# A change to a kernel

A Trainium2 kernel in raw Bass. Each change is traced through the code before it is run; then its result is given, and at the end why.

## The inputs

From the reference program:

~~~python
kernel_name = 'mk_sandwich_d1_jaxref_r8_cf1b76'
~~~

The reference program's inputs, by name, type and shape:

~~~text
L0_attn_x: float32 [16, 256, 256]
L0_attn_W_Q: float32 [16, 256, 128]
L0_attn_W_K: float32 [16, 256, 128]
L0_attn_W_V: float32 [16, 256, 128]
L0_attn_W_O: float32 [16, 128, 256]
L0_attn_b_Q: float32 [16, 128]
L0_attn_b_K: float32 [16, 128]
L0_attn_b_V: float32 [16, 128]
L0_attn_b_O: float32 [256]
L0_ffn_gate_W_packed: int32 [2048, 128]
L0_ffn_gate_scales: float32 [2048, 8]
L0_ffn_up_W_packed: int32 [2048, 128]
L0_ffn_up_scales: float32 [2048, 8]
L0_ffn_down_W_packed: int32 [256, 1024]
L0_ffn_down_scales: float32 [256, 64]
~~~

## The kernel

This version passes the check below. Parts that the changes do not touch are left out, as marked.

~~~python
import concourse.bass as bass
from concourse import mybir
from contextlib import ExitStack
F32 = mybir.dt.float32
F32R = mybir.dt.float32r
I32 = mybir.dt.int32
F16 = mybir.dt.float16
ALU = mybir.AluOpType
ACT = mybir.ActivationFunctionType
P = 128
D = 256
KT = D // P
HEADS = 16
E = 128
SEQ = 256
CHUNK = 512
TT = CHUNK // P
TOKENS = 16 * SEQ
NCH = TOKENS // CHUNK
HG = 4
EPS = 1e-5
MASKED = -100000.0 * float(E) ** 0.5
SCALE = float(E) ** -0.5
MLP = 2048
NT = MLP // P
BLK = 32
PIECES = 3 * NT
GELU_C = 0.7978845608028654
GELU_A = 0.044715
def both(a, b, h):
    return (a, h), (b, h if a == "q" else h + 1)
PAIRS = [both("q", "k", 0), both("q", "k", 1), both("v", "v", 0), both("v", "v", 2),
# ... lines 33 to 38 left out
FIRST_PAIRS = 6
def piece_of_step(n):
    c, j = n // HEADS, n % HEADS
    if c and j in W4_SLOTS:
        piece = (c - 1) * len(W4_SLOTS) + W4_SLOTS.index(j)
        return piece if piece < PIECES else None
    return None
def w4_place(unit):
    q, r = unit // 3, unit % 3
    return 4 * q + 2 * r if r < 2 else 2 * NT + 2 * q
def pairs_of_step(n):
    first = FIRST_PAIRS + 2 * n
    return range(first, min(first + 2, len(PAIRS)))
RAW = 2
FB, UB = 3, 3
W4_SLOTS = [1, 3, 5, 7, 9, 11, 13, 15]
X1_ROOTS, NEXT_ROOTS = 9, 13
class Tally:
    def __init__(self, sem, value=0):
        self.sem, self.value = sem, value
    def add(self, ins, by=1):
        ins.then_inc(self.sem, by)
        self.value += by
        return self.value
def split_count(kind, h):
    return 1 + [(kind, h) in pair for pair in PAIRS].index(True)
STEPS_ALL = NCH * HEADS
def step_plan(n):
    last = STEPS_ALL - 1
# ... lines 68 to 78 left out
    if n % HEADS == HEADS - 2:
        plan += [("xT", 0)]
    if n > 2:
        plan += [("out", n - 3)]
    if n % HEADS == HEADS - 2:
        plan += [("xT", 1)]
    if n > 1:
        plan += [("z", n - 2)]
    plan += [("pT", n - 1), ("scores", n + 1)]
    return plan + values if n % HG == 1 else plan
STEPS = [(n, kind, m) for n in range(STEPS_ALL + 1) for kind, m in step_plan(n)]
def vector_steps():
    for n in range(STEPS_ALL + 1):
        plan = step_plan(n)
        if n > 1 and ("scores", n + 1) in plan:
            plan.remove(("z", n - 2))
            plan.insert(plan.index(("scores", n + 1)) + 1, ("z", n - 2))
        yield from ((n, kind, m) for kind, m in plan)
FULLS = ("q", "k", "v", "z", "xT")
LAST_Z = ("z", STEPS_ALL - 1)
def whole(kind, m):
    return kind == "v" and m % 2 == 1
def full_key(n, kind, m):
    if kind == "xT":
        return (kind, n // HEADS + 1, m)
    if kind == "v":
        return (kind, n // HG, m)
    return (kind, m)
def full_places():
    place = {("xT", 0, 0): 0, ("xT", 0, 1): 1, ("q", 0): 2, ("k", 0): 3}
    gates, late, at = {}, [], len(place)
    for n, kind, m in STEPS:
        if kind == "gu" and m < 2:
            gates[m] = at
            at += 1
        elif kind in FULLS:
            key = full_key(n, kind, m)
            if kind == "z" and n == STEPS_ALL:
                at = place["z", m - 1] + FB
            if whole(kind, m):
                late.append(at)
            place[key] = at
            at += 1
    return place, gates, late
PLACE, GATES, LATE = full_places()
ORDER = {place: i for i, place in enumerate(sorted(PLACE.values()))}
SPLITS = {place: i for i, place in enumerate(sorted(set(PLACE.values()) - set(LATE)))}
COPIES = {place: i for i, place in enumerate(LATE)}
def bank_of(key):
    return PLACE[key] % FB
def nth(key):
    return ORDER[PLACE[key]] + 1
def split(key):
    return SPLITS[PLACE[key]] + 1
def copied(key):
    return COPIES[PLACE[key]] + 1
class Memory:
    def __init__(self, nc, ctx):
        def sb(name, shape, dt=F32):
            return ctx.enter_context(nc.sbuf_tensor(name, shape, dt))
        self.ident = sb("ident", [P, P])
        self.power = sb("power", [P, TT])
        self.stream = sb("stream", [P, TT, D])
# ... lines 142 to 148 left out
        self.x_in = sb("x_in", [P, TT, D])
# ... lines 150 to 183 left out
        self.first_raw = [self.raw[:, 0], self.raw[:, 1],
                          *(self.x_res[:, 2 * i:2 * i + 2, :] for i in range(2)),
                          *(p[:].rearrange("p a u b j -> p (a u b j)")[:, 0:2 * D].rearrange(
                              "p (a d) -> p a d", a=2) for p in self.back)]
        self.given = self.stream[:].rearrange("p (h a) d -> p h (a d)", h=2)
        places = [raw, backs[:].rearrange("p n a u b j -> p (n a u b j)")[:, 0:TT * D]]
        self.given_turned = [v.rearrange("p (a t h j) -> p a t h j", t=TT, h=2, j=BLK)
                             for v in places]
        def bank(name, shape):
            return ctx.enter_context(nc.psum_tensor(name, shape, F32))
# ... lines 194 to 199 left out
    def w4_at(self, part, piece):
        if piece < 2 * HEADS:
            return self.wqk_p[part][:].rearrange("p h m k e -> p (h m) k e")[:, piece:]
        return self.wv_p[part][:, piece - 2 * HEADS:]
    def raw_of(self, n):
        return self.first_raw[n] if n < FIRST_PAIRS else self.raw[:, n % RAW]
    def parts_of(self, pair):
        (kind, h), _ = pair
        if kind == "q":
            return [p[:, h].rearrange("p m k e -> p m (k e)") for p in self.wqk_p]
        if kind == "v":
            return [p[:, h:h + 2].rearrange("p h k e -> p h (k e)") for p in self.wv_p]
        return [p[:, h:h + 2] for p in self.wo_p]
class Signals:
    def __init__(self, nc, ctx):
        def sem(name):
            return ctx.enter_context(nc.semaphore(name))
# ... lines 217 to 224 left out
        self.w4 = sem("w4_dequantised")
        self.w4_hi = sem("w4_hi")
        self.w4_lo = sem("w4_lo")
        self.w4_stored = sem("w4_stored")
        self.w4_all = [sem(f"w4_loaded{q}") for q in range(NT // 2)]
        self.first_x = [sem(f"first_x_loaded{t}") for t in range(TT)]
        self.first_xn = sem("first_xn_ready")
        self.first_xT = sem("first_half_xT_ready")
        self.first_hi = sem("first_half_xT_hi")
        self.x = sem("x_loaded")
        self.xres = sem("x_res_loaded")
        self.res_used = sem("residual_added")
        self.stored = sem("x1_stored")
        self.given = sem("given_turned")
        self.given_sent = sem("turned_given_stored")
        self.given_back = sem("turned_given_back")
        self.var = sem("variance_ready")
        self.rstd = sem("rstd_ready")
        self.xn = sem("xn_ready")
        self.full = sem("full_ready")
        self.hi = sem("full_hi")
        self.lo = sem("full_lo")
        self.late = sem("v_late_copied")
        self.scores = sem("scores_ready")
        self.masked = sem("masked_ready")
# ... lines 250 to 260 left out
        self.pool = sem("pool_chain")
        self.xT = sem("x1nT_ready")
        self.xT_hi = sem("x1nT_hi")
        self.xT_lo = sem("x1nT_lo")
# ... lines 265 to 268 left out
        self.tanh = sem("tanh_ready")
        self.inter = sem("inter_ready")
        self.iT_hi = sem("inter_hi")
        self.iT_lo = sem("inter_lo")
        self.down = sem("down_ready")
        self.down_used = sem("down_evacuated")
        self.last_down = sem("last_down_ready")
        self.last_y = sem("last_y_ready")
        self.y = sem("y_ready")
        self.yres = sem("y_res_loaded")
        self.y_stored = sem("y_stored")
def x1_norm(c):
    return 2 * c + 2
def next_norm(c):
    return 2 * c + 3
def y_norm(c):
    return 2 * NCH + 2 * c + (2 if c < NCH else 1)
def y_next_norm(c):
    return 2 * NCH + 2 * c + 3
def mlp_plan(c, j):
    ahead = [("gu", j + 2)] if c < NCH - 1 or j + 2 < NT else []
    if c == 0 and j < 3:
        ahead = [("gu", 4)] if j == 0 else []
    if c == NCH - 1 and j >= NT - 4:
        ahead = [("gu", NT - 2), ("gu", NT - 1)] if j == NT - 4 else []
    if j == NT - 3:
        return ahead + ([("xT", 0)] if c < NCH - 1 else []) + [("down", j)]
    if j == NT - 2:
        return [("down", j)] + ahead
    return ahead + [("down", j)]
MLP_STEPS = [(c, j, kind, m) for c in range(NCH) for j in range(NT) for kind, m in mlp_plan(c, j)]
def slot(n):
    c, m = n // NT, n % NT
    if c == 0 and m < 4:
        return m % 2
    if c == 0:
        return (m - 2) % 3 if m < NT - 2 else m - NT + 3
    if n == NCH * NT - 1:
        return 0
    return 1 if m == NT - 1 else m % 3
def before_in_slot(n):
    return next((i for i in range(n - 1, -1, -1) if slot(i) == slot(n)), None)
def load_program(sp, mem, s, x_v, w_pairs, biases, words_v, scales_v, w4_v, x1_v, turned_v, given_v, out_v):
    half = TT // 2
    def chunk(view, c):
        return view[:, c * TT:(c + 1) * TT, :]
    def part_of(view, c, i):
        return view[:, c * TT + i * half:c * TT + (i + 1) * half, :]
    def load_w4(unit):
        q, r = unit // 3, unit % 3
        if r < 2:
            sp.wait_ge(s.full, nth(("k", (NCH - 1) * HEADS + 2 * q + r)))
        else:
            sp.wait_ge(s.full, nth(("v", (NCH - 1) * (HEADS // HG) + (2 * q + 1) // HG, TT - 1)))
        sp.wait_ge(s.w4_stored, 32 * PIECES)
        at = w4_place(unit)
        for part in range(2):
            sp.dma_start(mem.w4_at(part, at)[:, 0:2].bitcast(F32),
                         w4_v[part][:, 2 * unit:2 * unit + 2]).then_inc(s.w4_all[q], 16)
    def load_pair(n):
        if n < FIRST_PAIRS:
            sp.dma_start(mem.raw_of(n), w_pairs[n]).then_inc(s.first_w[n], 16)
        else:
            sp.wait_ge(s.w_split, n - RAW + 1 if n >= FIRST_PAIRS + RAW else RAW)
            sp.dma_start(mem.raw_of(n), w_pairs[n]).then_inc(s.w[n % RAW], 16)
    def next_x(c, i):
        if c:
            sp.wait_ge(s.xn, c)
        else:
            sp.wait_ge(s.first_xn, TT)
        if c == NCH - 1:
            sp.wait_ge(s.stored, 32 * (NCH - 2))
        src = part_of(x_v, c + 1, i) if c < NCH - 1 else part_of(x1_v, 0, i)
        sp.dma_start(mem.x_in[:, i * half:(i + 1) * half], src).then_inc(s.x, 16)
    def store_x1(c, i):
        sp.wait_ge(s.res_used, (c - 1) * 2 + i + 1)
        sp.dma_start(part_of(x1_v, c - 1, i),
                     mem.stream[:, i * half:(i + 1) * half]).then_inc(s.stored, 16)
    def load_res(c, i):
        if c:
            sp.wait_ge(s.res_used, c * 2)
        sp.dma_start(mem.x_res[:, i * half:(i + 1) * half], part_of(x_v, c, i)).then_inc(s.xres, 16)
    def w4_load(n):
        if n:
            sp.wait_ge(s.w4, n)
        sp.dma_start(mem.words[:], words_v[:, n * P:(n + 1) * P]).then_inc(s.words, 16)
        sp.dma_start(mem.scale[:], scales_v[:, n * P:(n + 1) * P].unsqueeze(1).broadcast_to(
            [P // 16, 16, P])).then_inc(s.words, 16)
    def w4_store(n):
        sp.wait_ge(s.w4_lo, n + 1)
        for part, src in enumerate((mem.w4_hi[:].bitcast(F32), mem.w4[:])):
            sp.dma_start(w4_v[part][:, n:n + 1], src.unsqueeze(1)).then_inc(s.w4_stored, 16)
    def send(n):
        i = n % 2
        sp.wait_ge(s.turned, 2 * n + 2)
        if n >= 2:
            sp.wait_ge(s.back, 64 * (n - 1))
        sp.dma_start(turned_v[i].rearrange("a i k c -> (a i) k c"),
                     mem.turned[:].rearrange("p k u b j -> p k (u b j)")).then_inc(s.sent, 16)
    def fetch(n):
        i = n % 2
        if n >= 2:
            sp.wait_ge(s.full, nth(("z", n - 2)))
        sp.wait_ge(s.sent, 16 * (n + 1))
        for k in range(4):
            sp.dma_start(mem.back[i][32 * k:32 * k + 32].rearrange("p a u b j -> p a (u b j)"),
                         turned_v[i][:, :, k].rearrange("a i c -> i a c")).then_inc(s.back, 16)
    def turn_given(n):
        view = mem.given_turned[0 if n < NCH - 1 else 1]
        sp.wait_ge(s.given, 2 * n + 2)
        if n:
            sp.wait_ge(s.given_back, 64 * n)
        sp.dma_start(given_v.rearrange("k i a c -> (k i) a c"),
                     view.rearrange("p a t h j -> p a (t h j)")).then_inc(s.given_sent, 16)
        sp.wait_ge(s.given_sent, 16 * (n + 1))
        for a in range(4):
            sp.dma_start(view[32 * a:32 * a + 32].rearrange("p k t h j -> p k (t h j)"),
                         given_v[:, :, a].rearrange("k i c -> i k c")).then_inc(s.given_back, 16)
    for t in range(TT):
        sp.dma_start(mem.x_in[:, t:t + 1], x_v[:, t:t + 1, :]).then_inc(s.first_x[t], 16)
    for n in range(FIRST_PAIRS):
        load_pair(n)
        if n == 1:
            bq, bk, bv, bo = biases
            for dst, src in ((mem.bias_q, bq), (mem.bias_k, bk), (mem.bias_v, bv)):
                sp.dma_start(dst[:], src[:, :]).then_inc(s.bias, 16)
            for i in range(2):
                sp.dma_start(mem.bias_o[:, i:i + 1], bo[i * P:(i + 1) * P].unsqueeze(1)).then_inc(s.bias, 16)
    for n in pairs_of_step(0):
        load_pair(n)
    for n in range(STEPS_ALL):
        c, j = n // HEADS, n % HEADS
        send(n)
        for pair in pairs_of_step(n + 1):
            load_pair(pair)
        fetch(n)
        if c and j == 5:
            turn_given(c - 1)
        if n == HEADS - 1:
            w4_load(0)
        done = piece_of_step(n - 1) if n else None
        if done is not None:
            w4_store(done)
            if done + 1 < PIECES:
                w4_load(done + 1)
        if j in (3, 5):
            next_x(c, (j - 3) // 2)
        elif c and j in (11, 13):
            store_x1(c, (j - 11) // 2)
        elif j == 15:
            load_res(c, 0)
            if c == NCH - 1:
                load_res(c, 1)
        elif c and j == 1:
            load_res(c - 1, 1)
        if c == NCH - 1 and j % HG == 1:
            for unit in (j // 2, j // 2 + 1):
                load_w4(unit)
    for unit in range(HEADS // 2, HEADS - 2):
        load_w4(unit)
    def finish_y(c):
        sp.wait_ge(s.y, c + 1)
        dst = chunk(out_v, c - 1) if c else chunk(x1_v, NCH - 1)
        sp.dma_start(dst, mem.stream[:]).then_inc(s.y_stored, 16)
        sp.dma_start(mem.x_res[:], chunk(x1_v, c)).then_inc(s.yres, 16)
    sp.wait_ge(s.stored, 32 * (NCH - 1))
    for c in range(NCH):
        if c == NCH - 2:
            sp.wait_ge(s.y_stored, 16)
        if c < NCH - 1:
            if c:
                sp.wait_ge(s.xT, c * KT)
            else:
                sp.wait_ge(s.xn, NCH)
            sp.dma_start(mem.x_in[:], chunk(x1_v, c + 1)).then_inc(s.x, 16)
        if c == 0:
            for unit in range(HEADS - 2, PIECES // 2):
                load_w4(unit)
        if c == NCH - 1:
            sp.wait_ge(s.y_stored, 16)
        turn_given(NCH - 1 + c)
        finish_y(c)
    for i in range(2):
        sp.wait_ge(s.last_y, i + 1)
        sp.dma_start(part_of(out_v, NCH - 1, i),
                     mem.stream[:, i * half:(i + 1) * half]).then_inc(s.y_stored, 16)
    sp.wait_ge(s.y_stored, 16 * NCH + 32)
def scalar_program(act, mem, s):
    def full(n, dst, bank, bias=None):
        act.wait_ge(s.full, n)
        if bias is None:
            return act.activation(dst, bank, ACT.Copy)
        return act.activation(dst, bank, ACT.Identity, bias=bias)
    def queries(n, i, bank, bias):
        by_half = bank.rearrange("p (b r e) -> p b r e", r=2, e=P)
        full(n, mem.qT[i][0][:], by_half[:, :, 1, :], bias)
        act.activation(mem.q_early[i][:], by_half[:, :, 0, :], ACT.Identity,
                       bias=bias).then_inc(s.hi, 1)
    def keys(n, i, bank, bias):
        by_half = bank.rearrange("p (b r e) -> p b r e", r=2, e=P)
        full(n, mem.kT[i][0][:], bank, bias)
        act.activation(mem.k_early[i][:], by_half[:, :, 0, :], ACT.Identity,
                       bias=bias).then_inc(s.hi, 1)
    def exps(u, i, b):
        act.wait_ge(s.masked, u + 1)
        pr, nmax, sums = mem.probs[b], mem.nmax[i][b], mem.sums[i][:, 2 * b:2 * b + 2]
        act.activation(pr[:, 0:P], pr[:, 0:P], ACT.Exp, bias=nmax[:, 0:1],
                       scale=-1.0, accum_out=sums[:, 0:1])
        act.activation(pr[:, P:384], pr[:, P:384], ACT.Exp, bias=nmax[:, 1:2],
                       scale=-1.0, accum_out=sums[:, 1:2]).then_inc(s.exp, 1)
    def w4_hi(n):
        act.wait_ge(s.w4, n + 1)
        if n:
            act.wait_ge(s.w4_stored, n * 32)
        act.activation(mem.w4_hi[:], mem.w4[:], ACT.Copy).then_inc(s.w4_hi, 1)
    def square(n, j):
        act.wait_ge(s.gate, n + 1)
        act.activation(mem.th[j % 2], mem.gbank[slot(n)][:], ACT.Square).then_inc(s.sq, 1)
    def tanh(n, j):
        act.wait_ge(s.arg, n + 1)
        act.activation(mem.th[j % 2], mem.th[j % 2], ACT.Tanh,
                       scale=GELU_C * GELU_A).then_inc(s.tanh, 1)
    def inter_hi(n, j):
        act.wait_ge(s.inter, n + 1)
        act.activation(mem.iT[j % 4][0], mem.act_v[j % 2], ACT.Copy).then_inc(s.iT_hi, 1)
    def weights_hi(n):
        if n < FIRST_PAIRS:
            act.wait_ge(s.first_w[n], 16)
        else:
            act.wait_ge(s.w[n % RAW], 16 * ((n - FIRST_PAIRS) // RAW + 1))
        act.activation(mem.parts_of(PAIRS[n])[0], mem.raw_of(n), ACT.Copy).then_inc(s.w_hi, 1)
    weights_hi(0)
    act.wait_ge(s.first_xT, 1)
    for kt in range(KT):
        act.activation(mem.xnT[0][:, kt, 0:SEQ], mem.ubank[kt][:, 0:SEQ],
                       ACT.Copy).then_inc(s.first_hi, 1)
    weights_hi(1)
    for kt in range(KT):
        key = ("xT", 0, kt)
        full(nth(key), mem.xnT[0][:, kt, SEQ:], mem.fbank[bank_of(key)][:, 0:SEQ]).then_inc(s.hi, 1)
    for n in range(2, FIRST_PAIRS):
        weights_hi(n)
    act.wait_ge(s.bias, 80)
    queries(nth(("q", 0)), 0, mem.fbank[bank_of(("q", 0))][:], mem.bias_q[:, 0:1])
    keys(nth(("k", 0)), 0, mem.fbank[bank_of(("k", 0))][:], mem.bias_k[:, 0:1])
    for n, kind, m in STEPS:
        c, j, h = n // HEADS, n % HEADS, m % HEADS
        if kind in FULLS:
            key = full_key(n, kind, m)
            count, bank = nth(key), mem.fbank[bank_of(key)][:]
            if kind == "q":
                queries(count, h % 2, bank, mem.bias_q[:, h:h + 1])
# ... lines 521 to 527 left out
            elif whole(kind, m):
                full(count, mem.v_late[:, m // 2, :], bank).then_inc(s.late, 1)
            elif kind == "v":
                full(count, mem.v[0][:, m // 2, :], bank).then_inc(s.hi, 1)
            elif kind == "z":
                full(count, mem.zT[0][:], bank, mem.bias_v[:, h:h + 1]).then_inc(s.hi, 1)
            else:
                full(count, mem.xnT[0][:, m, :], bank).then_inc(s.hi, 1)
        elif kind == "pT":
            act.wait_ge(s.back, 64 * (m + 1))
            act.activation(mem.pT[0][:].rearrange("p u b (a j) -> p (u b) a j", j=32),
                           mem.back[m % 2][:, :, 0:2].rearrange("p a u b j -> p (u b) a j"),
                           ACT.Copy).then_inc(s.pT_hi, 1)
        elif kind == "scores":
            for b in range(2):
                exps(2 * m + b, h % 2, b)
        elif kind == "out" and h == HEADS - 1:
            act.wait_ge(s.out, m // HEADS + 1)
            for i in range(2):
                last = act.activation(mem.given[:, i], mem.columns[i], ACT.Identity,
                                      bias=mem.bias_o[:, i:i + 1])
            last.then_inc(s.out_used, 1)
        elif kind == "gu":
            square(m, m)
            if m:
                inter_hi(m - 1, m - 1)
            tanh(m, m)
    act.wait_ge(s.w4_stored, PIECES * 32)
    act.wait_ge(s.words, PIECES * 32)
    for c, j, kind, m in MLP_STEPS:
        n = c * NT + m
        if kind == "xT":
            for kt in range(KT):
                act.wait_ge(s.xT, c * KT + kt + 1)
                act.activation(mem.xnT[0][:, kt, :], (mem.gbank, mem.hbank)[kt][0][:],
                               ACT.Copy).then_inc(s.xT_hi, 1)
        elif kind == "gu":
            square(n, m)
            inter_hi(n - 1, m - 1)
            tanh(n, m)
        elif m == NT - 1 and c == NCH - 1:
            inter_hi(n, m)
        elif m == NT - 1:
# ... lines 571 to 575 left out
def tensor_program(nc, pe, mem, s):
    def three(out, a, b, start, stop, skip=False):
        nc.tensor.matmul(out, a[0], b[0], start=start, stop=False, skip_group_check=skip)
        nc.tensor.matmul(out, a[0], b[1], start=False, stop=False, skip_group_check=skip)
        return nc.tensor.matmul(out, a[1], b[0], start=False, stop=stop, skip_group_check=skip)
    def bank_free(place):
        before = place - FB
        if before in COPIES:
            pe.wait_ge(s.late, COPIES[before] + 1)
        elif before >= 0:
            pe.wait_ge(s.lo, SPLITS[before] + 1)
    def project(bank, h, which):
        for kt in range(KT):
            last = three(bank[:], [p[:, h, which, kt, :] for p in mem.wqk_p],
                         [p[:, kt, :] for p in mem.xnT], kt == 0, kt == KT - 1)
        last.then_inc(s.full, 1)
    def transpose_x(src, kt, bank):
        for t in range(TT):
            last = nc.tensor.transpose(bank[:, t * P:(t + 1) * P], src[:, t, kt:D:KT], mem.ident[:])
        return last
    def scores(u, i, b):
        bank, o = mem.ubank[u % UB], b * SEQ
        nc.tensor.matmul(bank[:, 0:P], mem.q_early[i][:, b, :], mem.k_early[i][:, b, :],
                         start=True, stop=True)
        three(bank[:, P:384], [p[:, b, :] for p in mem.qT[i]],
              [p[:, o:o + SEQ] for p in mem.kT[i]], True, True).then_inc(s.scores, 1)
    def gate_up(n):
        i = n % NT
        if n < NT and i % 2 == 0:
            pe.wait_ge(s.w4_all[i // 2], 96)
        for up, banks in ((0, mem.gbank), (1, mem.hbank)):
            for kt in range(KT):
                piece = w4_place(3 * (i // 2) + i % 2) + up
                last = three(banks[slot(n)][:], [mem.w4_at(p, piece)[:, 0, kt, :] for p in range(2)],
                             [p[:, kt, :] for p in mem.xnT], kt == 0, kt == KT - 1)
            last.then_inc(s.up if up else s.gate, 1)
    pe.wait_ge(s.const, 3)
    for t in range(TT):
        pe.wait_ge(s.first_xn, t + 1)
        for kt in range(KT):
            bank = mem.ubank[kt] if t < 2 else mem.fbank[bank_of(("xT", 0, kt))]
            last = nc.tensor.transpose(bank[:, t % 2 * P:(t % 2 + 1) * P],
                                       mem.stream[:, t, kt:D:KT], mem.ident[:])
            if t == TT - 1:
                last.then_inc(s.full, 1)
        if t == 1:
            last.then_inc(s.first_xT, 1)
    pe.wait_ge(s.lo, KT)
    pe.wait_ge(s.w_split, split_count("k", 0))
    for m, kind in enumerate("qk"):
# ... lines 626 to 628 left out
    for n, kind, m in STEPS:
        c, j, h = n // HEADS, n % HEADS, m % HEADS
        if kind in FULLS:
            key = full_key(n, kind, m)
            bank = mem.fbank[bank_of(key)]
            bank_free(PLACE[key])
        if kind in ("q", "k"):
            if kind == "q" and m < HEADS:
                pe.wait_ge(s.w_split, split_count("k", m))
            if kind == "q" and h == 0:
                pe.wait_ge(s.lo, split(("xT", m // HEADS, KT - 1)))
            project(bank, h, 0 if kind == "q" else 1)
        elif kind == "xT":
            if m == 0:
                pe.wait_ge(s.xn, c + 1)
            transpose_x(mem.stream, m, bank).then_inc(s.full, 1)
        elif kind == "v":
            first = j // HG * HG
            if m == 0 and c == 0:
                pe.wait_ge(s.w_split, split_count("v", first + HG - 1))
            for kt in range(KT):
                last = three(bank[:].rearrange("p (h e) -> p h e", h=HG),
                             [p[:, kt, m * P:(m + 1) * P] for p in mem.xnT],
                             [p[:, first:first + HG, kt, :] for p in mem.wv_p],
                             kt == 0, kt == KT - 1)
            last.then_inc(s.full, 1)
        elif kind == "scores":
            pe.wait_ge(s.lo, split(("k", m)))
# ... lines 657 to 661 left out
        elif kind == "z":
# ... lines 663 to 667 left out
            for b in range(2):
# ... lines 669 to 672 left out
                last = nc.tensor.matmul(bank[:, o + P:o + SEQ].rearrange("p (a j) -> p a j", j=32),
                                        mem.v_late[:, b, e0:e0 + E], mem.back[m % 2][:, :, 2, b, :],
                                        start=False, stop=True)
            last.then_inc(s.full, 1)
        elif kind == "out":
            pe.wait_ge(s.lo, split(("z", m)))
            if h == 0 and m:
                pe.wait_ge(s.out_used, m // HEADS)
            if m < HEADS:
# ... lines 682 to 687 left out
        elif kind == "gu":
            if m == 0:
                pe.wait_ge(s.lo, split(("xT", NCH, KT - 1)))
            if m < 2:
                bank_free(GATES[m])
# ... lines 693 to 696 left out
    for c, j, kind, m in MLP_STEPS:
        n = c * NT + m
        if kind == "xT":
            pe.wait_ge(s.inter, c * NT + NT - 3)
            pe.wait_ge(s.xn, NCH + 1 + c)
            for kt in range(KT):
                transpose_x(mem.x_in, kt, (mem.gbank, mem.hbank)[kt][0]).then_inc(s.xT, 1)
        elif kind == "gu":
            ahead = c * NT + m
# ... lines 706 to 708 left out
            elif m == NT:
                pe.wait_ge(s.xT_lo, c * KT + KT)
            else:
                pe.wait_ge(s.inter, before_in_slot(ahead) + 1)
# ... lines 713 to 733 left out
def vector_program(dve, mem, s):
    chain = Tally(s.dve)
    xn, x_in, x_res = mem.stream, mem.x_in, mem.x_res
    def after(ins):
        chain.add(ins)
        dve.wait_ge(s.dve, chain.value)
    def full(n, dst, hi, bank, bias=None):
        dve.wait_ge(s.hi, n)
        if bias is None:
            ins = dve.tensor_tensor(dst, bank, hi.bitcast(F32), ALU.subtract)
        else:
            ins = dve.scalar_tensor_tensor(dst, bank, bias, hi.bitcast(F32), ALU.add, ALU.subtract)
        ins.then_inc(s.lo, 1)
    def queries(n, i, bank, bias):
        full(n, mem.qT[i][1][:], mem.qT[i][0][:],
             bank.rearrange("p (b r e) -> p b r e", r=2, e=P)[:, :, 1, :], bias)
    def mask_scores(u, i, b):
        bank, pr, nmax = mem.ubank[u % UB], mem.probs[b], mem.nmax[i][b]
        dve.wait_ge(s.scores, u + 1)
        if u >= 2:
            dve.wait_ge(s.turned, u - 1)
        for lo, hi, part, mask in ((0, P, 0, mem.mask[:, P:SEQ]), (P, 384, 1, mem.mask[:])):
            last = dve.tensor_tensor_reduce(
                out=pr[:, lo:hi], in0=bank[:, lo:hi], in1=mask, scale=-SCALE, scalar=3.0e38,
                op0=ALU.add, op1=ALU.min, accum_out=nmax[:, part:part + 1])
        last.then_inc(s.masked, 1)
    def invert_sums(n, i):
        for b in range(2):
            dve.wait_ge(s.exp, 2 * n + b + 1)
            dve.reciprocal(mem.rsum[i][:, 2 * b:2 * b + 2],
                           mem.sums[i][:, 2 * b:2 * b + 2]).then_inc(s.rsum, 1)
    def stats_of(src, t):
        for i in (t, t + 1):
            last = dve.bn_stats(mem.stats[:, i, :], src[:, i, :])
        after(last)
    def moments():
        for t in range(TT):
            last = dve.bn_aggr(mem.mv[:, t, :], mem.stats[:, t, :])
        last.then_inc(s.var, 1)
    def standardise(dst, src, t):
        for i in (t, t + 1):
            last = dve.tensor_scalar(dst[:, i, :], src[:, i, :], mem.mv[:, i, 0:1],
                                     mem.rstd[:, i:i + 1], ALU.subtract, ALU.mult)
        return last
    def turn_given(n, i):
        view = mem.given_turned[0 if n < NCH - 1 else 1]
        if i == 0 and n == 0:
            dve.wait_ge(s.w_split, len(PAIRS))
        dve.transpose(view[:, :, :, i, :].rearrange("p a t j -> p t a j"),
                      mem.given[:, i].rearrange("p (t a i) -> p t a i", t=TT, i=BLK)
                      ).then_inc(s.given, 1)
    def given_stats(n, t):
        dve.wait_ge(s.given_back, 64 * (n + 1))
        view = mem.given_turned[0 if n < NCH - 1 else 1]
        for i in (t, t + 1):
            last = dve.bn_stats(mem.stats[:, i, :], view[:, :, i].rearrange("p k h j -> p k (h j)"))
        after(last)
    def given_standard(n, t):
        view = mem.given_turned[0 if n < NCH - 1 else 1]
        for i in (t, t + 1):
            last = dve.tensor_scalar(mem.stream[:, i, :].rearrange("p (h k j) -> p h k j", h=2, j=BLK),
                                     view[:, :, i].rearrange("p k h j -> p h k j"),
                                     mem.mv[:, i, 0:1], mem.rstd[:, i:i + 1],
                                     ALU.subtract, ALU.mult)
        after(last)
    def finish_x1(part, c):
        if part in (-2, -1):
            dve.wait_ge(s.out_used, c)
            turn_given(c - 1, part + 2)
        elif part in (0, 1):
            given_stats(c - 1, 2 * part)
        elif part == 2:
            moments()
        elif part in (3, 4):
            dve.wait_ge(s.rstd, x1_norm(c))
            given_standard(c - 1, 2 * (part - 3))
        else:
            t = 2 * (part - 5)
            dve.wait_ge(s.xres, c * 32)
            dve.tensor_tensor(xn[:, t:t + 2, :], xn[:, t:t + 2, :], x_res[:, t:t + 2, :],
                              ALU.add).then_inc(s.res_used, 1)
    def norm_next_x(part, c):
        if part in (0, 1):
            dve.wait_ge(s.x, c * 32 + 32)
            stats_of(x_in, 2 * part)
        elif part == 2:
            moments()
        else:
            dve.wait_ge(s.rstd, next_norm(c))
            if c:
                dve.wait_ge(s.stored, c * 32)
            last = standardise(xn, x_in, 2 * (part - 3))
            if part == 4:
                last.then_inc(s.xn, 1)
    def spread(n):
        dve.wait_ge(s.words, n * 32 + 32)
        if n:
            dve.wait_ge(s.w4, n)
        after(dve.tensor_scalar(mem.spread[:], mem.words[:], 0xF0, 12, ALU.bitwise_and,
                                ALU.logical_shift_left))
        after(dve.scalar_tensor_tensor(mem.spread[:], mem.words[:], 0xF, mem.spread[:],
                                       ALU.bitwise_and, ALU.bitwise_or))
        dve.tensor_scalar(mem.words[:], mem.spread[:], 0x80008, 12, ALU.bitwise_and,
                          ALU.logical_shift_left)
        after(dve.tensor_scalar(mem.spread[:], mem.spread[:], 0x70007, 9, ALU.bitwise_and,
                                ALU.logical_shift_left))
        dve.tensor_tensor(mem.spread[:], mem.spread[:], mem.words[:],
                          ALU.bitwise_or).then_inc(s.spread, 1)
    X1_AT = {(3, "sum"): (-2,), (4, "sum"): (-1,), (6, "sum"): (0,), (8, "sum"): (1, 2),
             (9, "end"): (3, 4, 5, 6)}
    NEXT_AT = {(10, "sum"): (0,), (12, "sum"): (1, 2), (13, "end"): (3, 4)}
    def extra(c, j, place):
        for part in X1_AT.get((j, place), ()) if c else ():
            finish_x1(part, c)
        for part in NEXT_AT.get((j, place), ()):
            norm_next_x(part, c)
        piece = piece_of_step(c * HEADS + j)
        if piece is not None and place == ("end" if j % HG == 1 else "sum"):
            spread(piece)
    def argument(n, j):
        dve.wait_ge(s.sq, n + 1)
        dve.scalar_tensor_tensor(mem.th[j % 2], mem.th[j % 2], 1.0 / GELU_A,
                                 mem.gbank[slot(n)][:], ALU.add, ALU.mult).then_inc(s.arg, 1)
    def gated(n, j):
        dve.wait_ge(s.tanh, n + 1)
        act_v = mem.act_v[j % 2]
        after(dve.scalar_tensor_tensor(act_v, mem.th[j % 2], 1.0, mem.gbank[slot(n)][:],
                                       ALU.add, ALU.mult))
        dve.wait_ge(s.up, n + 1)
        dve.scalar_tensor_tensor(act_v, act_v, 0.5, mem.hbank[slot(n)][:],
                                 ALU.mult, ALU.mult).then_inc(s.inter, 1)
    def half_moments(i):
        for t in (2 * i, 2 * i + 1):
            last = dve.bn_aggr(mem.mv[:, t, :], mem.stats[:, t, :])
        last.then_inc(s.var, 1)
    for i in range(2):
        for t in (2 * i, 2 * i + 1):
            dve.wait_ge(s.first_x[t], 16)
            last = dve.bn_stats(mem.stats[:, t, :], x_in[:, t, :])
        after(last)
        half_moments(i)
    for t in range(TT):
        dve.wait_ge(s.rstd, t // 2 + 1)
        dve.tensor_scalar(xn[:, t, :], x_in[:, t, :], mem.mv[:, t, 0:1], mem.rstd[:, t:t + 1],
                          ALU.subtract, ALU.mult).then_inc(s.first_xn, 1)
    for kt in range(KT):
        dve.wait_ge(s.first_hi, kt + 1)
        dve.tensor_tensor(mem.xnT[1][:, kt, 0:SEQ], mem.ubank[kt][:, 0:SEQ],
                          mem.xnT[0][:, kt, 0:SEQ].bitcast(F32), ALU.subtract)
    for kt in range(KT):
        key = ("xT", 0, kt)
        full(split(key), mem.xnT[1][:, kt, SEQ:], mem.xnT[0][:, kt, SEQ:],
             mem.fbank[bank_of(key)][:, 0:SEQ])
    dve.wait_ge(s.bias, 80)
    queries(split(("q", 0)), 0, mem.fbank[bank_of(("q", 0))][:], mem.bias_q[:, 0:1])
    full(split(("k", 0)), mem.kT[0][1][:], mem.kT[0][0][:], mem.fbank[bank_of(("k", 0))][:],
         mem.bias_k[:, 0:1])
    dve.wait_ge(s.const, 3)
    for n, kind, m in vector_steps():
        c, j, h = n // HEADS, n % HEADS, m % HEADS
        if kind in FULLS:
            key = full_key(n, kind, m)
            if whole(kind, m):
                if m == TT - 1:
                    extra(c, j, "end")
                continue
            count, bank = split(key), mem.fbank[bank_of(key)][:]
            if kind == "q":
                queries(count, h % 2, bank, mem.bias_q[:, h:h + 1])
            elif kind == "k":
                full(count, mem.kT[h % 2][1][:], mem.kT[h % 2][0][:], bank, mem.bias_k[:, h:h + 1])
            elif kind == "v":
                full(count, mem.v[1][:, m // 2, :], mem.v[0][:, m // 2, :], bank)
            elif kind == "z":
                full(count, mem.zT[1][:], mem.zT[0][:], bank, mem.bias_v[:, h:h + 1])
                if n < STEPS_ALL - 1:
                    invert_sums(n + 1, (n + 1) % 2)
                    extra(c, j, "sum")
            else:
                full(count, mem.xnT[1][:, m, :], mem.xnT[0][:, m, :], bank)
        elif kind == "T":
            for b in range(2):
                dve.wait_ge(s.probs, 2 * m + b + 1)
                if m and b == 0:
                    dve.wait_ge(s.sent, 16 * m)
                dve.transpose(mem.turned[:, :, :, b, :].rearrange("p k u j -> p u k j"),
# ... lines 920 to 926 left out
        elif kind == "gu":
            argument(m, m)
            if m:
                if m > 1:
                    dve.wait_ge(s.iT_lo, m - 1)
                gated(m, m)
        elif kind == "out" and m == STEPS_ALL - 4:
            dve.wait_ge(s.turned, 2 * STEPS_ALL)
            gated(0, 0)
    y = mem.stream
    def finish_y(part, c):
        if part == -1:
            if c:
                dve.wait_ge(s.down_used, c)
            else:
                dve.wait_ge(s.out_used, NCH)
            for i in range(2):
                turn_given(NCH - 1 + c, i)
        elif part in (0, 1):
            given_stats(NCH - 1 + c, 2 * part)
            if part == 1:
                moments()
        elif part in (2, 3):
            dve.wait_ge(s.rstd, y_norm(c))
            given_standard(NCH - 1 + c, 2 * (part - 2))
        else:
            t = 2 * (part - 4)
            if c:
                dve.wait_ge(s.yres, c * 16)
            else:
                dve.wait_ge(s.xres, NCH * 32)
            last = dve.tensor_tensor(y[:, t:t + 2, :], y[:, t:t + 2, :], x_res[:, t:t + 2, :],
                                     ALU.add)
            if part == 5:
                last.then_inc(s.y, 1)
    def norm_next_y(part, c):
        if part in (0, 1):
            dve.wait_ge(s.x, NCH * 32 + (c + 1) * 16)
            stats_of(x_in, 2 * part)
            if part == 1:
                moments()
        elif part in (2, 3):
            dve.wait_ge(s.rstd, y_next_norm(c))
            last = standardise(x_in, x_in, 2 * (part - 2))
            if part == 3:
                last.then_inc(s.xn, 1)
    def between(c, m, j):
        if c == 0:
            for part in {4: (-1,), 7: (0, 1), 8: (2, 3), 9: (4, 5)}.get(m, ()):
                finish_y(part, c)
        else:
            for part in {0: (-1,), 2: (0, 1), 3: (2,), 4: (3,), 5: (4,), 6: (5,)}.get(j, ()):
                finish_y(part, c)
        if 7 <= j < 11 and c < NCH - 1:
            norm_next_y(j - 7, c)
    for c, j, kind, m in MLP_STEPS:
        n = c * NT + m
        if kind == "xT":
            for kt in range(KT):
                dve.wait_ge(s.xT_hi, c * KT + kt + 1)
                dve.tensor_tensor(mem.xnT[1][:, kt, :], (mem.gbank, mem.hbank)[kt][0][:],
                                  mem.xnT[0][:, kt, :].bitcast(F32),
                                  ALU.subtract).then_inc(s.xT_lo, 1)
        elif kind == "gu":
            argument(n, m)
            if n >= 2:
                dve.wait_ge(s.iT_lo, n - 1)
# ... lines 994 to 1012 left out
def pool_program(pool, mem, s):
# ... lines 1014 to 1023 left out
    chain = Tally(s.pool, 2)
    def roots(count):
        pool.wait_ge(s.var, count)
        chain.add(pool.tensor_scalar(mem.var_eps[:], mem.mv[:, :, 1], EPS, 1.0, ALU.add, ALU.mult))
        pool.wait_ge(s.pool, chain.value)
        pool.tensor_tensor(mem.rstd[:], mem.var_eps[:], mem.power[:], ALU.pow).then_inc(s.rstd, 1)
    def half_roots(count, i):
        pool.wait_ge(s.var, count)
        tiles = slice(2 * i, 2 * i + 2)
        chain.add(pool.tensor_scalar(mem.var_eps[:, tiles], mem.mv[:, tiles, 1], EPS, 1.0, ALU.add,
                                     ALU.mult))
        pool.wait_ge(s.pool, chain.value)
        pool.tensor_tensor(mem.rstd[:, tiles], mem.var_eps[:, tiles], mem.power[:, tiles],
                           ALU.pow).then_inc(s.rstd, 1)
    def scaled(n):
        pool.wait_ge(s.spread, n + 1)
        if n:
            pool.wait_ge(s.w4_stored, n * 32)
        pair = mem.spread[:].bitcast(F16).rearrange("p (w r) -> p r w", r=2)
        chain.add(pool.tensor_scalar(mem.scale[:], mem.scale[:], 16384.0, 1.0, ALU.mult, ALU.mult))
        pool.wait_ge(s.pool, chain.value)
        for r in range(2):
            last = pool.tensor_tensor(mem.w4[:, r, :], pair[:, r, :], mem.scale[:], ALU.mult)
        last.then_inc(s.w4, 1)
    def w4_lo(n):
        pool.wait_ge(s.w4_hi, n + 1)
        pool.tensor_tensor(mem.w4[:], mem.w4[:], mem.w4_hi[:].bitcast(F32),
                           ALU.subtract).then_inc(s.w4_lo, 1)
    def normalise(n, i):
        for b in range(2):
            pool.wait_ge(s.rsum, 2 * n + b + 1)
            pr = mem.probs[b]
            for lo, hi, part in ((0, P, 0), (P, 384, 1)):
                at = 2 * b + part
                last = pool.tensor_scalar(pr[:, lo:hi], pr[:, lo:hi], mem.rsum[i][:, at:at + 1],
                                          1.0, ALU.mult, ALU.mult)
            last.then_inc(s.probs, 1)
    def weights_lo(n):
        pool.wait_ge(s.w_hi, n + 1)
        hi, lo = mem.parts_of(PAIRS[n])
        pool.tensor_tensor(lo, mem.raw_of(n), hi.bitcast(F32),
                           ALU.subtract).then_inc(s.w_split, 1)
# ... lines 1066 to 1069 left out
    def inter_lo(n, j):
        pool.wait_ge(s.iT_hi, n + 1)
        hi, lo = mem.iT[j % 4]
        pool.tensor_tensor(lo, mem.act_v[j % 2], hi.bitcast(F32),
                           ALU.subtract).then_inc(s.iT_lo, 1)
    for n, kind, m in STEPS:
        c, j = n // HEADS, n % HEADS
        if kind == "T":
            normalise(m, m % 2)
            for pair in pairs_of_step(n):
                weights_lo(pair)
            piece = piece_of_step(n - 1) if n else None
            if piece is not None:
                scaled(piece)
                w4_lo(piece)
            if c and j == X1_ROOTS:
                roots(x1_norm(c))
            if j == NEXT_ROOTS:
                roots(next_norm(c))
        elif kind == "pT":
            pool.wait_ge(s.pT_hi, m + 1)
            hi, lo = mem.pT
            pool.tensor_tensor(lo[:].rearrange("p u b (a j) -> p (u b) a j", j=32),
                               mem.back[m % 2][:, :, 0:2].rearrange("p a u b j -> p (u b) a j"),
                               hi[:].bitcast(F32).rearrange("p u b (a j) -> p (u b) a j", j=32),
                               ALU.subtract).then_inc(s.pT_lo, 1)
        elif kind == "gu" and m:
            inter_lo(m - 1, m - 1)
    for c, j, kind, m in MLP_STEPS:
        if kind == "gu":
            inter_lo(c * NT + m - 1, m - 1)
            if m == (7 if c == 0 else 4):
                roots(y_norm(c))
            elif j == 8 and c < NCH - 1:
                roots(y_next_norm(c))
    inter_lo(NCH * NT - 1, NT - 1)
    for i in range(2):
        half_roots(y_norm(NCH) + i, i)
def block_kernel(nc, x, w_pairs, bq, bk, bv, bo, words, scales, out):
    x_v = x.rearrange("b (t p) d -> p (b t) d", p=P)
    out_v = out.rearrange("b (t p) d -> p (b t) d", p=P)
    x1 = nc.dram_tensor("x1_scratch", (TOKENS, D), F32, kind="Internal").ap()
    x1_v = x1.rearrange("(t p) d -> p t d", p=P)
    w4_v = [nc.dram_tensor(f"w4_{s}_scratch", (P, PIECES, 2, P), F32, kind="Internal").ap()
            for s in ("hi", "lo")]
    turned_v = nc.dram_tensor("turned_scratch", (2, 4, 32, 4, 192), F32, kind="Internal").ap()
    given_v = nc.dram_tensor("given_scratch", (4, 32, 4, TT * 2 * BLK), F32, kind="Internal").ap()
    with ExitStack() as ctx:
        mem, s = Memory(nc, ctx), Signals(nc, ctx)
        block = ctx.enter_context(nc.Block())
        @block.sync
        def _(sp):
            load_program(sp, mem, s, x_v, w_pairs, (bq, bk, bv, bo), words, scales, w4_v, x1_v,
                         turned_v, given_v, out_v)
        @block.scalar
        def _(act):
            scalar_program(act, mem, s)
        @block.tensor
        def _(pe):
            tensor_program(nc, pe, mem, s)
        @block.vector
        def _(dve):
            vector_program(dve, mem, s)
        @block.gpsimd
        def _(pool):
            pool_program(pool, mem, s)
def kernel(**inputs):
# ... lines 1137 to 1143 left out
    for kind in "qkv":
        heads[kind] = heads[kind].reshape(HEADS, P, KT, E)
    pairs = _np.stack([_np.stack([heads[kind][h].reshape(P, D) for kind, h in pair], axis=1)
                       for pair in PAIRS])
    q = NT // 2
    def columns(kind):
        gate, up = (given[f"ffn_{m}_{kind}"].reshape(q, P, 2, -1).transpose(3, 0, 2, 1)
                    for m in ("gate", "up"))
        down = given[f"ffn_down_{kind}"].reshape(2, P, q, -1).transpose(3, 2, 0, 1)
        gate_up = _np.stack([gate, up], axis=3).reshape(gate.shape[0], q, 4, P)
        pieces = _np.concatenate([gate_up, down], axis=2).reshape(gate.shape[0], PIECES * P)
        return _np.concatenate([pieces, pieces[:, :P]], axis=1)
    laid = {
# ... lines 1157 to 1163 left out
    for name, a in laid.items():
        a = _np.ascontiguousarray(a)
        arrays[f"in_{name}"] = a
        aps.append(nc.dram_tensor(f"in_{name}", a.shape, _mybir.dt.from_np(a.dtype),
                                  kind="ExternalInput").ap())
    out = nc.dram_tensor("out_0", (16, SEQ, D), _mybir.dt.float32, kind="ExternalOutput").ap()
# ... lines 1170 to 1173 left out
~~~

## The check

Each version is built for the chip and then run in the instruction-level simulator with its race detector on. The run must end, and the outputs must be finite and agree with the reference within bounds. A version can fail by a data race, a semaphore race, a deadlock, NaN or inf, wrong values, a read of memory that it has not written, or a refusal by the build. The simulator fills memory that was never written with NaN and refuses most reads of bytes that still belong to an earlier tile.

## Change 1, to the kernel above

~~~diff
--- before.py
+++ after.py
@@ -51,8 +51,8 @@
     return range(first, min(first + 2, len(PAIRS)))
 RAW = 2
 FB, UB = 3, 3
-W4_SLOTS = [1, 3, 5, 7, 9, 11, 13, 15]
-X1_ROOTS, NEXT_ROOTS = 9, 13
+W4_SLOTS = [1, 3, 5, 7, 9, 11, 13]
+X1_ROOTS, NEXT_ROOTS, FIRST_NEXT_ROOTS = 10, 2, 6
 class Tally:
     def __init__(self, sem, value=0):
         self.sem, self.value = sem, value
@@ -234,6 +234,7 @@
         self.x = sem("x_loaded")
         self.xres = sem("x_res_loaded")
         self.res_used = sem("residual_added")
+        self.first_stored = sem("first_x1_stored")
         self.stored = sem("x1_stored")
         self.given = sem("given_turned")
         self.given_sent = sem("turned_given_stored")
@@ -278,9 +279,9 @@
         self.yres = sem("y_res_loaded")
         self.y_stored = sem("y_stored")
 def x1_norm(c):
-    return 2 * c + 2
+    return 2 * c + 3
 def next_norm(c):
-    return 2 * c + 3
+    return 2 * c + 2 if c else 3
 def y_norm(c):
     return 2 * NCH + 2 * c + (2 if c < NCH else 1)
 def y_next_norm(c):
@@ -308,6 +309,11 @@
     return 1 if m == NT - 1 else m % 3
 def before_in_slot(n):
     return next((i for i in range(n - 1, -1, -1) if slot(i) == slot(n)), None)
+def stored_chunks(engine, s, chunks):
+    if chunks:
+        engine.wait_ge(s.first_stored, 32)
+    if chunks > 1:
+        engine.wait_ge(s.stored, 32 * (chunks - 1))
 def load_program(sp, mem, s, x_v, w_pairs, biases, words_v, scales_v, w4_v, x1_v, turned_v, given_v, out_v):
     half = TT // 2
     def chunk(view, c):
@@ -320,7 +326,7 @@
             sp.wait_ge(s.full, nth(("k", (NCH - 1) * HEADS + 2 * q + r)))
         else:
             sp.wait_ge(s.full, nth(("v", (NCH - 1) * (HEADS // HG) + (2 * q + 1) // HG, TT - 1)))
-        sp.wait_ge(s.w4_stored, 32 * PIECES)
+        sp.wait_ge(s.w4_stored, 32 * (2 * unit + 2))
         at = w4_place(unit)
         for part in range(2):
             sp.dma_start(mem.w4_at(part, at)[:, 0:2].bitcast(F32),
@@ -333,17 +339,18 @@
             sp.dma_start(mem.raw_of(n), w_pairs[n]).then_inc(s.w[n % RAW], 16)
     def next_x(c, i):
         if c:
-            sp.wait_ge(s.xn, c)
+            sp.wait_ge(s.full, nth(("xT", c, KT - 1)))
         else:
             sp.wait_ge(s.first_xn, TT)
         if c == NCH - 1:
-            sp.wait_ge(s.stored, 32 * (NCH - 2))
+            sp.wait_ge(s.first_stored, 32)
         src = part_of(x_v, c + 1, i) if c < NCH - 1 else part_of(x1_v, 0, i)
         sp.dma_start(mem.x_in[:, i * half:(i + 1) * half], src).then_inc(s.x, 16)
     def store_x1(c, i):
         sp.wait_ge(s.res_used, (c - 1) * 2 + i + 1)
         sp.dma_start(part_of(x1_v, c - 1, i),
-                     mem.stream[:, i * half:(i + 1) * half]).then_inc(s.stored, 16)
+                     mem.stream[:, i * half:(i + 1) * half]
+                     ).then_inc(s.stored if c > 1 else s.first_stored, 16)
     def load_res(c, i):
         if c:
             sp.wait_ge(s.res_used, c * 2)
@@ -402,7 +409,7 @@
         for pair in pairs_of_step(n + 1):
             load_pair(pair)
         fetch(n)
-        if c and j == 5:
+        if c and j == 7:
             turn_given(c - 1)
         if n == HEADS - 1:
             w4_load(0)
@@ -411,11 +418,15 @@
             w4_store(done)
             if done + 1 < PIECES:
                 w4_load(done + 1)
-        if j in (3, 5):
-            next_x(c, (j - 3) // 2)
-        elif c and j in (11, 13):
-            store_x1(c, (j - 11) // 2)
+        if c == 0 and j == 3:
+            for i in range(2):
+                next_x(c, i)
+        elif c and j == 14:
+            for i in range(2):
+                store_x1(c, i)
         elif j == 15:
+            for i in range(2) if c < NCH - 1 else ():
+                next_x(c + 1, i)
             load_res(c, 0)
             if c == NCH - 1:
                 load_res(c, 1)
@@ -431,7 +442,7 @@
         dst = chunk(out_v, c - 1) if c else chunk(x1_v, NCH - 1)
         sp.dma_start(dst, mem.stream[:]).then_inc(s.y_stored, 16)
         sp.dma_start(mem.x_res[:], chunk(x1_v, c)).then_inc(s.yres, 16)
-    sp.wait_ge(s.stored, 32 * (NCH - 1))
+    stored_chunks(sp, s, NCH - 1)
     for c in range(NCH):
         if c == NCH - 2:
             sp.wait_ge(s.y_stored, 16)
@@ -439,7 +450,7 @@
             if c:
                 sp.wait_ge(s.xT, c * KT)
             else:
-                sp.wait_ge(s.xn, NCH)
+                sp.wait_ge(s.full, nth(("xT", NCH, KT - 1)))
             sp.dma_start(mem.x_in[:], chunk(x1_v, c + 1)).then_inc(s.x, 16)
         if c == 0:
             for unit in range(HEADS - 2, PIECES // 2):
@@ -543,6 +554,7 @@
                 exps(2 * m + b, h % 2, b)
         elif kind == "out" and h == HEADS - 1:
             act.wait_ge(s.out, m // HEADS + 1)
+            stored_chunks(act, s, m // HEADS)
             for i in range(2):
                 last = act.activation(mem.given[:, i], mem.columns[i], ACT.Identity,
                                       bias=mem.bias_o[:, i:i + 1])
@@ -641,7 +653,7 @@
         elif kind == "xT":
             if m == 0:
                 pe.wait_ge(s.xn, c + 1)
-            transpose_x(mem.stream, m, bank).then_inc(s.full, 1)
+            transpose_x(mem.x_in, m, bank).then_inc(s.full, 1)
         elif kind == "v":
             first = j // HG * HG
             if m == 0 and c == 0:
@@ -820,9 +832,7 @@
             moments()
         else:
             dve.wait_ge(s.rstd, next_norm(c))
-            if c:
-                dve.wait_ge(s.stored, c * 32)
-            last = standardise(xn, x_in, 2 * (part - 3))
+            last = standardise(x_in, x_in, 2 * (part - 3))
             if part == 4:
                 last.then_inc(s.xn, 1)
     def spread(n):
@@ -839,14 +849,15 @@
                                 ALU.logical_shift_left))
         dve.tensor_tensor(mem.spread[:], mem.spread[:], mem.words[:],
                           ALU.bitwise_or).then_inc(s.spread, 1)
-    X1_AT = {(3, "sum"): (-2,), (4, "sum"): (-1,), (6, "sum"): (0,), (8, "sum"): (1, 2),
-             (9, "end"): (3, 4, 5, 6)}
-    NEXT_AT = {(10, "sum"): (0,), (12, "sum"): (1, 2), (13, "end"): (3, 4)}
+    X1_AT = {(4, "sum"): (-2,), (6, "sum"): (-1,), (8, "sum"): (0,), (9, "mid"): (1, 2),
+             (10, "sum"): (3,), (12, "sum"): (4,), (13, "mid"): (5, 6)}
+    NEXT_AT = {(0, "sum"): (0,), (1, "mid"): (1, 2), (2, "sum"): (3,), (5, "mid"): (4,)}
+    FIRST_NEXT_AT = {(5, "mid"): (0,), (5, "end"): (1, 2), (6, "sum"): (3,), (8, "sum"): (4,)}
     def extra(c, j, place):
+        for part in (NEXT_AT if c else FIRST_NEXT_AT).get((j, place), ()):
+            norm_next_x(part, c)
         for part in X1_AT.get((j, place), ()) if c else ():
             finish_x1(part, c)
-        for part in NEXT_AT.get((j, place), ()):
-            norm_next_x(part, c)
         piece = piece_of_step(c * HEADS + j)
         if piece is not None and place == ("end" if j % HG == 1 else "sum"):
             spread(piece)
@@ -894,8 +905,7 @@
         if kind in FULLS:
             key = full_key(n, kind, m)
             if whole(kind, m):
-                if m == TT - 1:
-                    extra(c, j, "end")
+                extra(c, j, "end" if m == TT - 1 else "mid")
                 continue
             count, bank = split(key), mem.fbank[bank_of(key)][:]
             if kind == "q":
@@ -972,13 +982,15 @@
                 last.then_inc(s.xn, 1)
     def between(c, m, j):
         if c == 0:
-            for part in {4: (-1,), 7: (0, 1), 8: (2, 3), 9: (4, 5)}.get(m, ()):
+            for part in {4: (-1,), 8: (0, 1), 9: (2, 3), 10: (4, 5)}.get(m, ()):
                 finish_y(part, c)
         else:
             for part in {0: (-1,), 2: (0, 1), 3: (2,), 4: (3,), 5: (4,), 6: (5,)}.get(j, ()):
                 finish_y(part, c)
-        if 7 <= j < 11 and c < NCH - 1:
-            norm_next_y(j - 7, c)
+        first = 7 if c else 9
+        if j in (first, first + 1) and c < NCH - 1:
+            for part in (0, 1):
+                norm_next_y(2 * (j - first) + part, c)
     for c, j, kind, m in MLP_STEPS:
         n = c * NT + m
         if kind == "xT":
@@ -1082,10 +1094,10 @@
             if piece is not None:
                 scaled(piece)
                 w4_lo(piece)
+            if j == (NEXT_ROOTS if c else FIRST_NEXT_ROOTS):
+                roots(next_norm(c))
             if c and j == X1_ROOTS:
                 roots(x1_norm(c))
-            if j == NEXT_ROOTS:
-                roots(next_norm(c))
         elif kind == "pT":
             pool.wait_ge(s.pT_hi, m + 1)
             hi, lo = mem.pT
@@ -1098,9 +1110,9 @@
     for c, j, kind, m in MLP_STEPS:
         if kind == "gu":
             inter_lo(c * NT + m - 1, m - 1)
-            if m == (7 if c == 0 else 4):
+            if m == (8 if c == 0 else 4):
                 roots(y_norm(c))
-            elif j == 8 and c < NCH - 1:
+            elif j == (7 if c else 9) and c < NCH - 1:
                 roots(y_next_norm(c))
     inter_lo(NCH * NT - 1, NT - 1)
     for i in range(2):
~~~

### Trace

1. The hunks, in order.
- `W4_SLOTS` loses 15. `X1_ROOTS, NEXT_ROOTS, FIRST_NEXT_ROOTS` become 10, 2, 6.
- New semaphore `first_stored`.
- `x1_norm` and `next_norm` are renumbered.
- New helper `stored_chunks`.
- `load_w4` waits for `32 * (2 * unit + 2)` instead of all pieces.
- `next_x` waits on `full` of the xT transposes, and for x1 on `first_stored`.
- `store_x1` picks a semaphore by chunk.
- Sync schedule: `turn_given` at j 7, x loads at (0,3) and at j 15, stores at j 14.
- Sync waits before the MLP change.
- Act waits for stores before writing `mem.given`.
- PE transposes `mem.x_in`. DVE standardises `x_in` in place and drops its `stored` wait.
- DVE tables gain "mid". `between` and the Pool root positions move.

2. Do seven slots cover the pieces? NCH=8 and PIECES=48. Chunks 1..7 give 49 places. Piece 47 is 6*7+5, so c=7, j=11, n=123. The 49th is cut by `piece < PIECES`. Sync stores piece 47 at n=124, and DVE's place "sum" or "end" exists for each odd j. Coverage closes.

3. Can `w4_stored >= 32*(2*unit+2)` be met by the wrong DMAs? Store n follows `w4_lo(n)`, which follows `scaled(n)` with `pool.wait_ge(s.w4_stored, n * 32)`. Thus store n begins only after all earlier stores have landed, and the threshold means pieces 0..2*unit+1 are complete. Unit 0 needs 64, unit 7 (c=7, j=13) needs 512, unit 23 needs 1536. By c=7, j=13 stores through piece 47 are issued. The DRAM read is of exactly pieces 2*unit and 2*unit+1. Neither race nor deadlock here. The destination weights keep their `full` waits.

4. Does the weaker wait lose another order? Formerly `w4_all` told PE, and through it Act, that every store was done before gate 0. Now the `w4_stored` thresholds behind gate 0's `w4_all` wait ask for only six pieces. Act still has `act.wait_ge(s.w4_stored, PIECES * 32)` before MLP_STEPS, but the early "gu" steps precede it. An overlap of `th` or `iT` with `w4`, `w4_hi` or `words` would matter, and those Memory lines are left out. This remains an uncertainty and not a finding.

5. Who owns `x_in`? `next_x(0, i)` at n=3 waits `first_xn` 4, after all four initial standardisations read it; `s.x` becomes 32. DVE stats at (0,5) wait 32, standardise at (6,sum) and (8,sum), and `xn` becomes 1. PE at n=14 waits `xn` 1 and transposes for keys (xT,1,0) and (xT,1,1). Sync at n=15 calls `next_x(1, i)`, waiting for `full` of (xT,1,1), and loads chunk 2; `s.x` reaches 64, matching `c * 32 + 32` for c=1. Middle trip c=4: the load at (3,15) waits for (xT,4,1), brings chunk 5 and makes 160. Last: at (6,15) `next_x(7, i)` waits `first_stored` 32 and loads x1 chunk 0; `s.x` is 256, and the norm in c=7 makes `xn` 8. PE at (7,14) reads it. The MLP load waits for (xT,8,1), and then `NCH * 32 + 16` fits. Each batch is separated from the next by DVE, PE and sync.

6. Norm counters. Two `half_moments` make `var` 2. Chunk 0 next is 3. For c=1, next is 4 and x1 is 5, equal to `2c+2` and `2c+3`. For c=7 they are 16 and 17. `y_norm(0)` is 18, `y_next_norm(0)` is 19. The Pool call order is NEXT then X1, at j 2 and 10, agreeing with DVE.

7. Could `mv` or `rstd` be replaced between split parts 3 and 4? For c>=1, NEXT runs (0,sum), (1,mid), (2,sum), (5,mid). X1 overwrites `mv` only at (9,mid). X1 parts 3 and 4 run at 10 and 12, and the next stats are at (0,sum) of the following chunk. For c=0, parts run at 5, 5, 6, 8. "mid" arises for v m=1 and "end" for m=3, because `whole` selects odd m; values exist when `n % HG == 1`, matching j 1, 5, 9, 13. Moments always occur a step before the Pool roots (1 to 2, 9 to 10, 5 to 6), and the DVE consumer sits in that same step. T's place within the plan is left out, but Pool waits only for an earlier DVE step's moments. The root cycle closes.

8. `stream` and `given` are the same bytes. Act's "out" with m=15 comes at n=18. Earlier stream readers are PE's initial transposes, ordered by `act.wait_ge(s.out, 1)`. At m=31 (n=34), `stored_chunks(act, s, 1)` waits `first_stored` 32, from `store_x1(1, i)` at n=30. At m=47 it additionally waits `stored` 32, from c=2. At m=127 it waits 192: chunks c=2..7 give six times 32. Thus the DMA reads finish before Act overwrites, and DVE's `given_standard` inherits this through `out_used`. The removed DVE wait is covered.

9. Can `stored` be met by mixed increments? Store c+1 needs `res_used`, hence `out_used`, hence Act's completed wait for chunk c. Both halves are waited for together. `stored_chunks(sp, s, 7)` is the full total of 32 and 192. The c=1 stores go only to `first_stored`. No ambiguity.

10. Sync blocking. At j=7 `turn_given(c-1)` needs DVE (4,sum) and (6,sum); DVE needs `given_back` only at (8,sum). At j=14 the store needs DVE (13,mid), whose inputs were sent, fetched and loaded earlier. At j=15 `next_x` needs PE step 14, which needs `xn` from (5,mid), or from (8,sum) in chunk 0. `load_res(c, 0)` waits `res_used` 2c, also done by 13. Act's wait at (c+1,2) follows sync's (c,14). No cycle appears.

11. `raw` as turned storage. DVE still waits `w_split` for all PAIRS at n=0, now later. Readers in parts 3 and 4 precede the next transpose on DVE, and the round trip through `given_v` is waited for by `given_back`.

12. MLP c=0. gu m=8, 9, 10 have j=6, 7, 8. `finish_y` moments run at m=8 and Pool roots at m=8; parts 2, 3 at m=9, the add at m=10. `norm_next_y` has moments at j=9 with Pool roots at j=9 (m=11), and parts 2, 3 at j=10, before xT at j=13. For c>=1, finish parts end at j=6, moments and roots are at j=7, standardise at j=8. Pool's `inter_lo(m-1)` before the roots waits for Act's `inter_hi(m-1)`, which needs the previous gated result and stands behind `square(m)`. The exact call point of `between` is left out, but either side of `gated` works.

13. The in-place standardise is an elementwise fp32 DVE op with equal input and output patterns, legal in SBUF. PE reads the same dtype and shape as from `stream`. One semaphore is added; the total cannot be formed.

14. Weighing: no printed line yields a fault. The riskiest new access is Act's write of `mem.given` over a stream still being stored, closed by `stored_chunks(act, s, m // HEADS)`. The remaining doubt is the unseen aliasing in step 4. The forecast is a pass.

Verdict before the run: it passes the check (chance of passing: 80 in 100).

### Result

The version passed the check. It also gave the right result on a Trainium2 chip.

## Why change 1 passed

A near version deadlocked:

~~~text
DeadlockException: Deadlock detected!
simulate(): machine quiescent with 36 timeline(s) still parked — deadlock:
  core 0 I-11204: parked on SemWait { wait: SyncWait { sync_type: semaphore, id: 146, ant_name: Some("full_lo"), wait_mode: sem_ge_imm, wait_value: Some(422), wait_reg: None }, receive_overhead_ns: 29 }
  core 0 I-1528: parked on SemWait { wait: SyncWait { sync_type: semaphore, id: 117, ant_name: Some("w4_stored"), wait_mode: sem_ge_imm, wait_value: Some(1536), wait_reg: None }, receive_overhead_ns: 0 }
[cut]
~~~

From that version to this one:

~~~diff
--- before.py
+++ after.py
@@ -327,5 +327,5 @@
         else:
             sp.wait_ge(s.full, nth(("v", (NCH - 1) * (HEADS // HG) + (2 * q + 1) // HG, TT - 1)))
-        sp.wait_ge(s.w4_stored, 32 * PIECES)
+        sp.wait_ge(s.w4_stored, 32 * (2 * unit + 2))
         at = w4_place(unit)
         for part in range(2):
~~~

The riskiest place is `load_w4` on the sync queue. With seven entries in `W4_SLOTS`, chunks 1 to 6 handle 42 pieces, and pieces 42 to 47 fall in chunk 7. Piece 47 belongs to step 7 * 16 + 11 = 123, and its `w4_store` is issued at step 124.

The first `load_w4` calls, for units 0 and 1, come at step 113. By then the queue has issued stores for pieces 0 to 41 only, worth at most 42 * 32 = 1344. The near version waits there for `32 * PIECES` = 1536, but the missing stores stand later on the same queue, so the wait blocks its own producers. The message shows this wait: `w4_stored`, wait value 1536. The `full_lo` wait for 422 is likely downstream; the message does not pair them.

The passing line asks for `32 * (2 * unit + 2)`: 64 for unit 0, 128 for unit 1 and 512 for unit 7 at step 125. Those stores are already issued. The smaller value is also sufficient. `scaled(n)` waits for `n * 32` before `w4_lo(n)` lets store n begin, so increments of different pieces cannot mix. By the Trainium skill's DMA page, data has landed only at the full count.

With eight slots, piece 47 was stored at step 112, so the old wait could be met. The deadlock rule comes from the code.

The trace in hindsight. The forecast was right. Step 3 decided it: it matched each unit's threshold to the two pieces it reads and used `scaled(n)` to exclude mixed increments. It did not count the stores issued at step 113 (42, worth 1344) or say that the old 1536 would block. Steps 5 to 10 close the `x_in`, norm-counter and `stream` reuse risks. 

Step 4's doubt about aliasing rested on left-out Memory lines. The pass found no race or wrong value there in the simulator, and the chip gave the right result, but the layout stays unseen. Steps 7 and 12 noted that the place of T and the call point of `between` are unseen, and argued that neither matters. The run completed with both.

To carry over. When a change spreads a series of stores over more steps, recount how many the queue has issued before each wait on their total. A wait for stores that come later on its own queue can never be met, so wait only for the pieces about to be read, and check that increments of later pieces cannot fill that count.
